# A change to a kernel

A Trainium2 kernel in raw Bass. Each change is traced through the code before it is run; then its result is given, and at the end why.

## The inputs

From the reference program:

~~~python
kernel_name = 'mk_macaron_d1_jaxref_r4_7d5bcb'
_drawn_inputs = setup_inputs
def setup_inputs(seed: int=0):
    np.random.seed(seed)
    _w = jnp.asarray
    def _L0_attn_setup():
        import jax, jax.numpy as jnp
        import numpy as np
        LOCAL_RADIUS = 127
        TOKENS_PER_BLOCK = 16
        NEG = -1000000000.0
        def _concat_3_blocks(x):
            p = jnp.pad(x, [(0, 0), (1, 1), (0, 0), (0, 0), (0, 0)])
            return jnp.concatenate([p[:, :-2], p[:, 1:-1], p[:, 2:]], axis=2)
        def _softmax_with_extra_logit(x, axis=-1):
            m = jnp.maximum(jax.lax.stop_gradient(x.max(axis, keepdims=True)), 0)
            unnorm = jnp.exp(x - m)
            denom = unnorm.sum(axis, keepdims=True) + jnp.exp(-m)
            return unnorm / denom
        key = jax.random.key(seed)
        ks = jax.random.split(key, 5)
        B, L, D, H, dh = (2, 1024, 256, 16, 64)
        return {'x': jax.random.normal(ks[0], (B, L, D), jnp.float32), 'Wq': jax.random.normal(ks[1], (D, H, dh), jnp.float32) * 0.02, 'Wk': jax.random.normal(ks[2], (D, H, dh), jnp.float32) * 0.02, 'Wv': jax.random.normal(ks[3], (D, H, dh), jnp.float32) * 0.02, 'Wo': jax.random.normal(ks[4], (H, dh, D), jnp.float32) * 0.02}
    _L0_attn_in = _L0_attn_setup()
    def _L0_ffn_setup():
        import jax, jax.numpy as jnp
        import numpy as np
        EPS = 1e-08
        def _ternary_linear(x, w):
            alpha = jnp.mean(jnp.abs(w))
            w_t = jnp.sign(w) * (jnp.abs(w) > 0.5 * alpha).astype(w.dtype)
            w_q = w + jax.lax.stop_gradient(w_t - w)
            d = x.shape[-1]
            rms = jnp.sqrt(jnp.sum(x * x, axis=-1, keepdims=True)) / jnp.sqrt(jnp.asarray(d, x.dtype))
            x_norm = x / (rms + EPS)
            return jnp.einsum('bsd,fd->bsf', x_norm, w_q)
        key = jax.random.key(seed)
        k1, k2, k3 = jax.random.split(key, 3)
        d_model, d_ff = (256, 1024)
        B, S = (4, 1024)
        x = jax.random.normal(k1, (B, S, d_model), dtype=jnp.float32)
        w_up = jax.random.normal(k2, (d_ff, d_model), dtype=jnp.float32) * 0.02
        w_down = jax.random.normal(k3, (d_model, d_ff), dtype=jnp.float32) * 0.02
        return {'x': x, 'w_up': w_up, 'w_down': w_down}
    _L0_ffn_in = _L0_ffn_setup()
    _d = {'L0_attn_x': _L0_attn_in['x'], 'L0_attn_Wq': _L0_attn_in['Wq'], 'L0_attn_Wk': _L0_attn_in['Wk'], 'L0_attn_Wv': _L0_attn_in['Wv'], 'L0_attn_Wo': _L0_attn_in['Wo'], 'L0_ffn_w_up': _L0_ffn_in['w_up'], 'L0_ffn_w_down': _L0_ffn_in['w_down']}
    _x0 = _d['L0_attn_x']
    _d['L0_attn_x'] = jax.random.normal(jax.random.fold_in(jax.random.key(seed), 1), (4, 2048, 256), dtype=_x0.dtype)
    del _x0
    return _d
def setup_inputs(seed=0):
    import zlib
    import numpy as np
    out = dict(_drawn_inputs(seed))
    spreads = {}
    factors = {'L0_attn_Wq': 2.959, 'L0_attn_Wk': 3.139}
    for name, (base, spread) in spreads.items():
        noise = np.random.default_rng([zlib.crc32(name.encode()), seed]).standard_normal(out[name].shape)
        drawn = base * np.exp(spread * noise) if base else spread * noise
        out[name] = jnp.asarray(drawn.astype(out[name].dtype))
    for name, factor in factors.items():
        out[name] = (out[name] * factor).astype(out[name].dtype)
    return out
~~~

## The kernel

This version passes the check below. Parts that the changes do not touch are left out, as marked.

~~~python
import concourse.bass as bass
import numpy as np
from concourse import mybir
from contextlib import ExitStack
F32 = mybir.dt.float32
F16 = mybir.dt.float16
BF16 = mybir.dt.bfloat16
I32 = mybir.dt.int32
U16 = mybir.dt.uint16
ALU = mybir.AluOpType
ACT = mybir.ActivationFunctionType
AX_X = mybir.AxisListType.X
# ... lines 13 to 15 left out
P = 128
D = 256
KD = D // P
FF = 1024
NF = FF // P
H, DH = 16, 64
HD = H * DH
NPAIR = H // 2
BATCH, SEQ = 4, 2048
NBLK = BATCH * SEQ // P
BLK_PER_BATCH = SEQ // P
TB = 4
TOK = TB * P
NTILE = NBLK // TB
GROUP = 16
GPB = P // GROUP
LN_EPS = 1e-5
RMS_EPS = 1e-8
NEG = -1.0e30
FRONT, BEHIND = 1, 3
HI, LO = 0, 1
INNER, FIRST, LAST = 0, 1, 2
LEFT, SIDE_TILE, OWN, RIGHT = range(4)
PRELOADED = 2
class Persistent:
    def __init__(self, nc, ctx):
        def sb(name, shape, dt):
            return ctx.enter_context(nc.sbuf_tensor(name, shape, dt))
        self.x = sb("x_resident", [P, FRONT + NBLK + BEHIND, D], F32)
        self.w_up = sb("w_up_ternary_T", [P, KD, FF], F16)
        self.w_down = sb("w_down_ternary_T", [P, NF, D], F16)
# ... lines 47 to 52 left out
        self.group16 = sb("group_one_hot", [P, GPB], F16)
# ... lines 54 to 56 left out
    def block(self, n):
        if isinstance(n, int):
            return self.x[:, FRONT + n, :]
        return self.x[:, bass.ds(n + FRONT, 1), :].rearrange("p a d -> p (a d)")
def prepare(nc, w, x_in, wq, wk, wv, wo, w_up, w_down):
    with ExitStack() as ctx:
        def sb(name, shape, dt):
            return ctx.enter_context(nc.sbuf_tensor(name, shape, dt))
        def sem(name):
            return ctx.enter_context(nc.semaphore(name))
# ... lines 67 to 80 left out
        turned = [ctx.enter_context(nc.psum_tensor(f"turned{i}", [P, 4, P], F16)) for i in range(2)]
        up_loaded, down_loaded = sem("up_loaded"), sem("down_loaded")
        raw_loaded = [sem(f"raw_{n}_loaded") for n in "qkvo"]
        x_loaded = sem("first_x_loaded")
# ... lines 85 to 87 left out
        dve_step, tern_ready = sem("dve_step"), sem("tern_ready")
        inv2_ready, high_ready = sem("inv2_ready"), sem("high_ready")
        turn_done, turn_copied = sem("turn_done"), sem("turn_copied")
        block = ctx.enter_context(nc.Block())
        @block.sync
        def _(sp):
            sp.dma_start(raw_up[:], w_up.rearrange("(c p) d -> p c d", p=P)).then_inc(up_loaded, 16)
            sp.dma_start(raw_down[:], w_down.rearrange("(c p) f -> p c f", p=P)).then_inc(down_loaded, 16)
# ... lines 96 to 101 left out
            first = PRELOADED * TB
            sp.dma_start(w.x[:, FRONT:FRONT + first], x_in.rearrange("b (n p) d -> p (b n) d", p=P)[:, 0:first, :]
                         ).then_inc(x_loaded, 16)
            sp.wait_ge(x_loaded, 16)
        @block.gpsimd
        def _(pool):
            for t in (w.ident32, w.ident16, w.mask):
                nc.gpsimd.memset(t[:], 0.0).then_inc(pool_step, 1)
            nc.gpsimd.memset(w.group16[:], 1.0).then_inc(pool_step, 1)
# ... lines 111 to 114 left out
            nc.gpsimd.affine_select(out=w.group16[:], in_=w.group16[:], compare_op=ALU.is_ge, fill=0.0,
                                    base=0, pattern=[[-GROUP, GPB]], channel_multiplier=1).then_inc(pool_step, 1)
            pool.wait_ge(pool_step, 5)
            nc.gpsimd.affine_select(out=w.group16[:], in_=w.group16[:], compare_op=ALU.is_ge, fill=0.0,
                                    base=GROUP - 1, pattern=[[GROUP, GPB]],
# ... lines 120 to 129 left out
        def _(dve):
            steps = [0]
            def step(ins):
                steps[0] += 1
                ins.then_inc(dve_step, 1)
                dve.wait_ge(dve_step, steps[0])
            nc.vector.memset(w.x[:, 0, :], 0.0)
            nc.vector.memset(w.x[:, FRONT + NBLK:, :], 0.0)
            nc.vector.memset(w.g[:, :, :, BATCH * P:], 0.0)
            dve.wait_ge(up_loaded, 16)
            nc.vector.tensor_reduce(absum[:, 0:1], raw_up[:], AX_XY, ALU.add,
                                    apply_absolute_value=True).then_inc(absum_ready, 1)
            dve.wait_ge(down_loaded, 16)
            nc.vector.tensor_reduce(absum[:, 1:2], raw_down[:], AX_XY, ALU.add,
                                    apply_absolute_value=True).then_inc(absum_ready, 1)
            dve.wait_ge(absum_everywhere, 1)
            nc.vector.tensor_scalar(thr[:], absum_all[:], 1.0 / (FF * D), 0.5, ALU.mult, ALU.mult).then_inc(dve_step, 1)
            step(nc.vector.tensor_scalar(neg_thr[:], absum_all[:], 1.0 / (FF * D), -0.5, ALU.mult, ALU.mult))
            steps[0] += 1
            dve.wait_ge(dve_step, steps[0])
            for n, (src, dst) in enumerate(((raw_up, tern_up), (raw_down, tern_down))):
                flat_in = src[:].rearrange("p a b -> p (a b)")
                flat_out = dst[:].rearrange("p a b -> p (a b)")
                step(nc.vector.tensor_scalar(positive[:], flat_in, neg_thr[:, n:n + 1], None, ALU.is_lt))
                nc.vector.scalar_tensor_tensor(out=flat_out, in0=flat_in, scalar=thr[:, n:n + 1], in1=positive[:],
                                               op0=ALU.is_gt, op1=ALU.subtract).then_inc(tern_ready, 1)
                dve.wait_ge(tern_ready, n + 1)
            for n in range(4):
                dve.wait_ge(raw_loaded[n], 16)
                nc.vector.tensor_reduce(wmax[:, n:n + 1], raw[n][:], AX_X, ALU.max,
                                        apply_absolute_value=True).then_inc(wmax_ready, 1)
            dve.wait_ge(wmax_everywhere, 1)
            step(nc.vector.tensor_scalar(wmax[:], wmax_all[:], 2.0 ** -30, None, ALU.max))
            step(nc.vector.tensor_scalar(pow2[:].bitcast(I32), wmax[:].bitcast(I32), 0x7F800000, None, ALU.bitwise_and))
            nc.vector.tensor_scalar(inv2[:].bitcast(I32), pow2[:].bitcast(I32), -1, 0x7F000000,
                                    ALU.mult, ALU.add).then_inc(inv2_ready, 1)
            dve.wait_ge(inv2_ready, 1)
            step(nc.vector.scalar_tensor_tensor(out=w.qk_scale[:], in0=pow2[:, 0:1], scalar=DH ** -0.5,
                                                in1=pow2[:, 1:2], op0=ALU.mult, op1=ALU.mult))
            nc.vector.tensor_scalar(w.neg_qk_scale[:], w.qk_scale[:], -1.0, None, ALU.mult)
            nc.vector.tensor_tensor(w.vo_scale[:], pow2[:, 2:3], pow2[:, 3:4], ALU.mult)
            for n, dst in enumerate([*w.wqkv, w.wo]):
                flat = dst[:].rearrange("p s a b -> p s (a b)")
                dve.wait_ge(high_ready, n + 1)
                nc.vector.scalar_tensor_tensor(out=flat[:, LO], in0=raw[n][:], scalar=inv2[:, n:n + 1],
                                               in1=flat[:, HI], op0=ALU.mult, op1=ALU.subtract)
        @block.tensor
        def _(pe):
            pe.wait_ge(consts_ready, 7)
            for n in range(8):
                pe.wait_ge(tern_ready, 1 + n // 4)
                if n >= 2:
                    pe.wait_ge(turn_copied, n - 1)
                for j in range(4):
                    m = (4 * n + j) % 16
                    if n < 4:
                        k, f = divmod(m, NF)
                        src = tern_up[:, f, k * P:(k + 1) * P]
                    else:
                        f, k = divmod(m, KD)
                        src = tern_down[:, k, f * P:(f + 1) * P]
                    last = nc.tensor.transpose(turned[n % 2][:, j, :], src, w.ident16[:])
                last.then_inc(turn_done, 1)
        @block.scalar
        def _(act):
            up = w.w_up[:].rearrange("p k f -> p (k f)")
            down = w.w_down[:].rearrange("p f d -> p (f d)")
            for n in range(8):
                act.wait_ge(turn_done, n + 1)
                dst = (up if n < 4 else down)[:, (n % 4) * 512:(n % 4 + 1) * 512]
                nc.scalar.activation(dst, turned[n % 2][:].rearrange("p a b -> p (a b)"),
                                     ACT.Copy).then_inc(turn_copied, 1)
            act.wait_ge(inv2_ready, 1)
            for n, dst in enumerate([*w.wqkv, w.wo]):
                nc.scalar.activation(dst[:, HI].rearrange("p a b -> p (a b)"), raw[n][:], ACT.Copy,
                                     scale=inv2[:, n:n + 1]).then_inc(high_ready, 1)
# ... lines 206 to 211 stand in the diff
        def psum(name, shape, dt=F32):
            return ctx.enter_context(nc.psum_tensor(f"{name}_{tag}", shape, dt))
        def sem(name):
            return ctx.enter_context(nc.semaphore(f"{name}_{tag}"))
        stats = sb("stats", [P, TB, 6], F32)
        mv = sb("mean_var", [P, TB, 2], F32)
        pow_in = sb("pow_in", [P, 2, TB], F32)
        pow_exp = sb("pow_exp", [P, 3, TB], F32)
        pow_out = sb("pow_out", [P, 2, TB], F32)
# ... lines 221 to 234 stand in the diff
        stats2 = sb("stats2", [P, TB, 6], F32)
# ... lines 236 to 580 stand in the diff
    FIRST_ORDER = [SK1, V1, Q0, XTR, Q1, SV1, K0, YT1, K1, OUTP, YT0, V0]
    LAST_ORDER = [V1, Q0, XTR, Q1, K0, YT1, K1, SK0, OUTP, YT0, V0, SV0]
    SIDE_LAST, RIGHT_FIRST, OWN_FIRST = ORDERS = ((LEFT, OWN, RIGHT, SIDE_TILE), (RIGHT, LEFT, OWN, SIDE_TILE),
                                                  (OWN, RIGHT, LEFT, SIDE_TILE))
    MASK_OF = {SIDE_LAST: 0, RIGHT_FIRST: 4, OWN_FIRST: 3}
    PIECES = [[(V1, 0)], [(V1, 1)], [(Q0, 0)], [(Q0, 1)], [(XTR, 0), (Q1, 0)], [(Q1, 1)], [(K0, 0)], [(K0, 1), (YT1, 0)],
              [(K1, 0)], [(K1, 1)], [(OUTP, 0)], [(OUTP, 1)], [(OUTP, 2)], [(OUTP, 3)],
              [(YT0, 0), (V0, 0)], [(V0, 1)]]
    XTR_SLOT = 4
    FIRST_SIDE = {0: SK1, 5: SV1}
    LAST_SIDE = {9: SK0, 15: SV0}
    TURNS = (XTR, YT1, YT0)
    KEYS, QUERIES, VALUES = (K0, K1, SK0, SK1), (Q0, Q1), (V0, V1, SV0, SV1)
    SECOND = (K1, Q1, V1, SK1, SV1, YT1)
    N_PIECES = {k: 1 if k in TURNS else 4 if k == OUTP else 2 for k in range(14)}
    NI = len(PLAIN)
    RING = 4
    SIDE = RING
    U = RING * H
    ROUNDS = BLK_PER_BATCH // RING
    STATS_SLOT, NORM_SLOT = 12, 14
    SCORE_AHEAD, EXP_AHEAD, SPLIT_AHEAD, TURN_AHEAD, PV_LAG = 4, 3, 2, 1, 3
    NBUF = 4
    NPARTS = 6
    CLEARED = 1 + NBUF + NPARTS + 1 + 3
# ... lines 606 to 608 left out
    PRE_ORDER = [kind for kind, _ in PRE]
    PRE_ITEMS = len(PRE)
    with ExitStack() as ctx:
        def sb(name, shape, dt):
            return ctx.enter_context(nc.sbuf_tensor(name, shape, dt))
        def psum(name, shape, dt=F32):
            return ctx.enter_context(nc.psum_tensor(name, shape, dt))
        def sem(name):
            return ctx.enter_context(nc.semaphore(name))
        stats = sb("b_stats", [P, 6], F32)
        mv = sb("b_mean_var", [P, 2], F32)
        var_eps = sb("b_var_eps", [P, 1], F32)
        minus_half = sb("b_minus_half", [P, 1], F32)
        rstd = sb("b_rstd", [P, 1], F32)
        xn = sb("b_x_normed", [P, D], F32)
        xt = [sb(f"b_xT{n}", [P, KD, 2, P], F16) for n in range(2)]
        qs = sb("q_parts", [P, 2, 2, HD], F16)
        kr = sb("k_parts", [P, RING + 1, 2, HD], F16)
        vr = sb("v_parts", [P, RING + 1, 2, HD], F16)
        probs = [sb(f"probs{n}", [P, 4 * P], F32) for n in range(NBUF)]
        parts_of = [sb(f"probs_split{n}", [P, 2, 4 * P], F16) for n in range(NPARTS)]
        pt = [sb(f"probsT{n}", [P, 2 * 4, P], F16) for n in range(NPARTS)]
# ... lines 631 to 636 left out
        yt = sb("yT_parts", [P, 2, NPAIR, P], F16)
        score_ps = [psum(f"score_ps{n}", [P, 4 * P]) for n in range(NBUF)]
        y_ps = [psum(f"y_ps{n}", [P, HD // 2]) for n in range(2)]
        item_ps = [psum(f"item_ps{n}", [P, 4 * P]) for n in range(2)]
        class Events:
            def __init__(self, name, ahead=0):
                self.sem, self.ahead = sem(name), ahead
            def wait(self, eng, n):
                eng.wait_ge(self.sem, n + 1 + self.ahead)
# ... lines 646 to 651 left out
        turned = [sem(f"turned_back{n}") for n in range(NPARTS)]
# ... lines 653 to 658 left out
        dve_step, cleared, half_set = sem("b_dve_step"), sem("b_cleared"), sem("half_set")
        y_cleared = sem("y_cleared")
        block = ctx.enter_context(nc.Block())
        class At:
# ... lines 663 to 686 left out
            def before(self, j):
                return self.items + sum(len(o) for o in self.orders[:j])
            def place(self, j, kind):
# ... lines 690 to 695 left out
                before = sum(n >= len(prefix) for n in banked) if j >= 0 else -1
# ... lines 697 to 714 left out
        def finished(at, j, h):
            side = side_item(at, j, h)
# ... lines 717 to 744 left out
        def mask_of(at, v):
            cols = columns(place_of(at, v))
            first = MASK_OF[order_of(at, v)] * P
            return w.mask[:, first + cols.start:first + cols.stop]
        def tiles_of(at, v):
            j, place = v // H, place_of(at, v)
            slots = {LEFT: (j - 1) % RING, SIDE_TILE: SIDE, OWN: j % RING, RIGHT: (j + 1) % RING}
            tiles = [(t, slots[key]) for t, key in enumerate(order_of(at, v))]
# ... lines 753 to 762 left out
        def half(v):
            return (v % H) // (H // 2)
        @block.sync
        def _(sp):
            def turn_probs(at, v):
                plo_done.wait(sp, at.heads + v)
                pv_done.wait(sp, at.heads + v - NPARTS)
                sp.dma_start_transpose(pt[ring(at, v)][:, turned_tiles(at, v)], flat(at, v)).then_inc(turned[ring(at, v)], 16)
# ... lines 771 to 773 left out
            sp.wait_ge(cleared, CLEARED)
            for n in range(NPARTS):
                sp.dma_start_transpose(pt[n][:], parts_of[n][:].rearrange("p s n -> p (s n)")).then_inc(turned[n], 16)
                sp.wait_ge(turned[n], 16)
# ... lines 778 to 781 left out
            for v in range(TURN_AHEAD - NPARTS, TURN_AHEAD):
                sp.wait_ge(turned[ring(end, v)], turn_count(end, v))
        @block.gpsimd
        def _(pool):
            nc.gpsimd.memset(minus_half[:], -0.5).then_inc(half_set, 1)
            pool.wait_ge(half_set, 1)
            def inverse_deviation(n):
                pool.wait_ge(var_done, n + 1)
                nc.gpsimd.tensor_tensor(rstd[:], var_eps[:], minus_half[:], ALU.pow).then_inc(rstd_done, 1)
            def split_low(at, v):
                cols = columns(place_of(at, v))
                pool.wait_ge(phi_done[v % 4], at.quarters + v // 4 + 1)
                nc.gpsimd.tensor_tensor(parts_of[ring(at, v)][:, LO, low_columns(place_of(at, v))], probs[v % NBUF][:, cols],
                                        parts_of[ring(at, v)][:, HI, cols], ALU.subtract).then_inc(plo_done.sem, 1)
# ... lines 796 to 810 left out
            pool.sem_inc(plo_done.sem, NBUF)
# ... lines 812 to 816 left out
        def _(pe):
            def parts(out, left, right, tiles, n):
                for k in tiles:
                    for m, (a, b) in enumerate(((HI, HI), (HI, LO), (LO, HI))):
                        last = nc.tensor.matmul(out, left(k, a), right(k, b), start=(k == 0 and m == 0),
# ... lines 822 to 825 left out
            def project(kind, bank, source, pieces=(0, 1)):
                c = int(kind in SECOND)
                if kind not in VALUES:
                    wt = w.wqkv[1 if kind in KEYS else 0]
                    for r in range(4):
                        if r // 2 in pieces:
                            cols = slice((4 * c + r) * P, (4 * c + r + 1) * P)
                            last = parts(bank[:, r * P:(r + 1) * P], lambda k, s: wt[:, s, k, cols], source,
                                         range(KD), KD)
                else:
                    cols = slice(512 * c, 512 * c + 512)
                    last = parts(bank[:], source, lambda k, s: w.wqkv[2][:, s, k, cols], pieces, KD)
                if 1 in pieces:
                    last.then_inc(item_done, 1)
            def turn_x(bank, n):
                pe.wait_ge(xn_done, n + 1)
                for k in range(KD):
                    last = nc.tensor.transpose(bank[:, k * P:(k + 1) * P], xn[:, k * P:(k + 1) * P], w.ident32[:])
                last.then_inc(item_done, 1)
            def turn_y(h, e):
                bank = y_ps[h]
                y_done.wait(pe, e)
                for r in range(4):
                    last = nc.tensor.transpose(bank[:, r * P:(r + 1) * P], y[:, r * P:(r + 1) * P], w.ident32[:])
                last.then_inc(item_done, 1)
            def project_out(bank, turned_y, pieces=(0, 1, 2, 3)):
# ... lines 852 to 856 left out
                if 3 in pieces:
                    last.then_inc(item_done, 1)
# ... lines 859 to 887 left out
            def values(at, v):
                j, h = divmod(v, H)
                if h == 0:
                    pe.wait_ge(lo_done, at.before(j))
                if h == H // 2:
                    pe.wait_ge(lo_done, at.item(j, YT1) + 1)
                pe.wait_ge(turned[ring(at, v)], turn_count(at, v))
# ... lines 895 to 901 left out
                last.then_inc(pv_done.sem, 1)
# ... lines 903 to 962 left out
            pe.sem_inc(pv_done.sem, NPARTS + 1 - PV_LAG)
# ... lines 964 to 1192 left out
~~~

## The check

Each version is built for the chip and then run in the instruction-level simulator with its race detector on. The run must end, and the outputs must be finite and agree with the reference within bounds. A version can fail by a data race, a semaphore race, a deadlock, NaN or inf, wrong values, a read of memory that it has not written, or a refusal by the build. The simulator fills memory that was never written with NaN and refuses most reads of bytes that still belong to an earlier tile.

## Change 1, to the kernel above

~~~diff
--- before.py
+++ after.py
@@ -206,6 +206,7 @@
 def ffn_phase(nc, w, x_in=None, out=None):
     first = x_in is not None
     tag = "a" if first else "c"
+    LAG, RING_H = 3, 4
     with ExitStack() as ctx:
         def sb(name, shape, dt):
             return ctx.enter_context(nc.sbuf_tensor(f"{name}_{tag}", shape, dt))
@@ -221,14 +222,13 @@
         rms_eps = sb("rms_eps", [P, TB], F32)
         rms = sb("rms", [P, TB], F32)
         in_scale = sb("in_scale", [P, TB], F32)
-        xn = sb("x_normed", [P, TB, D], F32)
-        xt = [[sb(f"xT{s}{b}", [P, KD, TOK], F16) for b in range(2)] for s in "hl"]
-        h = sb("h", [P, NF, TOK], F32)
-        hs = [[sb(f"h{s}{b}", [P, NF, TOK], F16) for b in range(2)] for s in "hl"]
-        hsq = sb("h_squared", [P, TOK, NF + 1], F32)
-        sqsum = sb("squares_over_tiles", [P, TOK], F32)
-        ones = sb("ones", [P, P], F32)
-        ms = sb("mean_square", [P, TB], F32)
+        xn = [sb(f"x_normed{b}", [P, 2, D], F32) for b in range(2)]
+        xt = [[sb(f"xT{s}{b}", [P, KD, 2 * P], F16) for b in range(2)] for s in "hl"]
+        h = [sb(f"h{b}", [P, FF], F32) for b in range(2)]
+        h_parts = [[sb(f"h{s}{b}", [P, FF], F16) for b in range(RING_H)] for s in "hl"]
+        hT = [[sb(f"hT{s}{b}", [P, NF, P], F16) for b in range(RING_H)] for s in "hl"]
+        squares = sb("squares", [P, FF], F32)
+        ms = [sb(f"mean_square{b}", [P, TB], F32) for b in range(2)]
         h_rms = sb("h_rms", [P, TB], F32)
         h_rms_eps = sb("h_rms_eps", [P, TB], F32)
         out_scale = sb("out_scale", [P, TB], F32)
@@ -236,345 +236,284 @@
         mv2 = sb("mean_var2", [P, TB, 2], F32)
         var_eps2 = sb("var_eps2", [P, TB], F32)
         rstd2 = sb("rstd2", [P, TB], F32)
-        xn2 = sb("x_normed2", [P, TB, D], F32)
-        xn2s = [sb(f"x_normed2{s}", [P, TB, D], F16) for s in "hl"]
-        xT_ps = psum("xT_ps", [P, KD, TOK])
-        h_ps = [psum(f"h_ps{b}", [P, TOK]) for b in range(2)]
+        xn2 = [sb(f"x_normed2{b}", [P, 2, D], F32) for b in range(2)]
+        group32 = sb("group_one_hot32", [P, GPB], F32)
+        xT_ps = psum("xT_ps", [P, KD, 2 * P])
+        h_ps = [psum(f"h_ps{b}", [P, FF]) for b in range(2)]
         y_ps = psum("y_ps", [P, TB, D])
-        s_ps = psum("s_ps", [P, TB, P])
         g_ps = psum("g_ps", [P, KD, TB * GPB])
-        x_loaded = [sem(f"x_loaded{b}") for b in range(2)]
-        const_ready = sem("const_ready")
+        x_loaded = [sem(f"x_loaded{b}") for b in range(8)] if first else []
+        const_ready, group_ready = sem("const_ready"), sem("group_ready")
         dve_step = sem("dve_step")
         var_ready, rstd_ready, xn_ready = sem("var_ready"), sem("rstd_ready"), sem("xn_ready")
         turned, xhi_ready, xlo_ready = sem("turned"), sem("xhi_ready"), sem("xlo_ready")
         up_done, gelu_done, hhi_ready, hlo_ready = sem("up_done"), sem("gelu_done"), sem("hhi_ready"), sem("hlo_ready")
-        sq_done, half_summed, sqsum_ready, s_done = sem("sq_done"), sem("half_summed"), sem("sqsum_ready"), sem("s_done")
-        rms_step, h_rms_step = sem("rms_step"), sem("h_rms_step")
-        ms_ready, h_rms_ready, down_done, y_added = sem("ms_ready"), sem("h_rms_ready"), sem("down_done"), sem("y_added")
+        h_turned = [[sem(f"h{s}_turned{b}") for b in range(RING_H)] for s in "hl"]
+        sq_done, rms_step, h_rms_step = sem("sq_done"), sem("rms_step"), sem("h_rms_step")
+        h_rms_ready, down_done, y_added = sem("h_rms_ready"), sem("down_done"), sem("y_added")
         var2_ready, rstd2_ready, xn2_ready = sem("var2_ready"), sem("rstd2_ready"), sem("xn2_ready")
-        xn2hi_ready, xn2lo_ready = sem("xn2hi_ready"), sem("xn2lo_ready")
-        g_done, g_copied, stored = sem("g_done"), sem("g_copied"), sem("stored")
-        passed = sem("passed")
-        def separate(eng):
-            eng.sem_inc(passed, 1)
+        side_done, g_copied, stored = sem("side_done"), sem("g_copied"), sem("stored")
         block = ctx.enter_context(nc.Block())
-        def tiles(eng, step):
-            step(0, 0)
-            step(1, 1)
-            with eng.Fori(1, NTILE // 2 - 1) as pair:
-                step(pair * 2, 0)
-                step(pair * 2 + 1, 1)
-            for t in range(NTILE - 2, NTILE + (2 if first else 1)):
-                step(t, t % 2)
-        def known(t):
-            return isinstance(t, int)
+        STEPS = range(NBLK + (9 if first else 4))
         @block.sync
         def _(sp):
             if first:
                 src = x_in.rearrange("b (n p) d -> p (b n) d", p=P)
-                def load(t, b):
-                    if not known(t) or t >= PRELOADED + 2:
-                        sp.wait_ge(x_loaded[b], (t - b) * 8 - 16)
-                        separate(sp)
-                    dst = w.x[:, FRONT + t * TB:FRONT + (t + 1) * TB, :] if known(t) else w.x[:, bass.ds(t * TB + FRONT, TB), :]
-                    s = src[:, t * TB:(t + 1) * TB, :] if known(t) else src[:, bass.ds(t * TB, TB), :]
-                    sp.dma_start(dst, s).then_inc(x_loaded[b], 16)
-                load(2, 0)
-                load(3, 1)
-                with sp.Fori(2, NTILE // 2) as pair:
-                    load(pair * 2, 0)
-                    load(pair * 2 + 1, 1)
+                def load(n):
+                    sp.dma_start(w.x[:, FRONT + n:FRONT + n + 1, :], src[:, n:n + 1, :]).then_inc(x_loaded[n % 8], 16)
+            def turn_h(n, s, ready):
+                sp.wait_ge(ready, n + 1)
+                if n >= RING_H and s == HI:
+                    sp.wait_ge(down_done, n - RING_H + 1)
+                sp.dma_start_transpose(hT[s][n % RING_H][:], h_parts[s][n % RING_H][:]).then_inc(h_turned[s][n % RING_H], 16)
             if out is not None:
                 dst = out.rearrange("b (n p) d -> p (b n) d", p=P)
-                with sp.Fori(0, NTILE) as t:
-                    sp.wait_ge(y_added, t * TB + TB)
-                    separate(sp)
-                    sp.dma_start(dst[:, bass.ds(t * TB, TB), :],
-                                 w.x[:, bass.ds(t * TB + FRONT, TB), :]).then_inc(stored, 16)
-                sp.wait_ge(stored, 16 * NTILE)
+                def store(n):
+                    sp.wait_ge(y_added, n + 1)
+                    sp.dma_start(dst[:, n:n + 1, :], w.x[:, FRONT + n:FRONT + n + 1, :]).then_inc(stored, 16)
+            ahead = PRELOADED * TB + 4
+            if first:
+                for n in range(PRELOADED * TB, ahead):
+                    load(n)
+            for n in range(NBLK):
+                turn_h(n, HI, hhi_ready)
+                turn_h(n, LO, hlo_ready)
+                if first and n + ahead < NBLK:
+                    load(n + ahead)
+                if out is not None and n >= 6:
+                    store(n - 6)
+            if out is not None:
+                for n in range(NBLK - 6, NBLK):
+                    store(n)
+                sp.wait_ge(stored, 16 * NBLK)
+            for s in (HI, LO):
+                for b in range(RING_H):
+                    sp.wait_ge(h_turned[s][b], 16 * (NBLK // RING_H))
         @block.gpsimd
         def _(pool):
-            nc.gpsimd.memset(ones[:], 1.0).then_inc(const_ready, 1)
             nc.gpsimd.memset(pow_exp[:, 0], -0.5).then_inc(const_ready, 1)
             nc.gpsimd.memset(pow_exp[:, 1:], 0.5).then_inc(const_ready, 1)
-            pool.wait_ge(const_ready, 3)
+            pool.wait_ge(const_ready, 2)
             def rstd(t):
                 pool.wait_ge(var_ready, t + 1)
                 nc.gpsimd.tensor_tensor(pow_out[:], pow_in[:], pow_exp[:, 1:], ALU.pow).then_inc(rms_step, 1)
                 pool.wait_ge(rms_step, 2 * t + 1)
-                separate(pool)
                 nc.gpsimd.tensor_scalar(rms_eps[:], pow_out[:, 0], RMS_EPS, None, ALU.mult).then_inc(rms_step, 1)
                 pool.wait_ge(rms_step, 2 * t + 2)
                 nc.gpsimd.tensor_tensor(rms[:], rms_eps[:], pow_out[:, 1], ALU.add).then_inc(rstd_ready, 1)
-            def h_lo(t, b, c):
-                pool.wait_ge(hhi_ready, t * 4 + c + 1)
-                if not known(t) or t >= 2:
-                    pool.wait_ge(down_done, (t - 1) * TB)
-                f = slice(2 * c, 2 * c + 2)
-                nc.gpsimd.tensor_tensor(hs[LO][b][:, f], h[:, f], hs[HI][b][:, f],
-                                        ALU.subtract).then_inc(hlo_ready, 1)
-            def step(t, b):
-                busy = not known(t) or t < NTILE
-                earlier = first and (not known(t) or t >= 2)
-                if known(t) and t == 0:
-                    if first:
-                        pool.sem_inc(xn2lo_ready, 1)
-                    rstd(0)
-                if earlier:
-                    pool.wait_ge(var2_ready, t - 1)
-                    nc.gpsimd.tensor_tensor(rstd2[:], var_eps2[:], pow_exp[:, 0], ALU.pow).then_inc(rstd2_ready, 1)
-                if not known(t) or t + 1 < NTILE:
+            def hidden_rms(t):
+                pool.wait_ge(sq_done, TB * t + TB)
+                nc.gpsimd.tensor_tensor(h_rms[:], ms[t % 2][:], pow_exp[:, 1], ALU.pow).then_inc(h_rms_step, 1)
+                pool.wait_ge(h_rms_step, t + 1)
+                nc.gpsimd.tensor_scalar(h_rms_eps[:], h_rms[:], 2 * RMS_EPS, None, ALU.add).then_inc(h_rms_ready, 1)
+            def rstd_second(t):
+                pool.wait_ge(var2_ready, t + 1)
+                nc.gpsimd.tensor_tensor(rstd2[:], var_eps2[:], pow_exp[:, 0], ALU.pow).then_inc(rstd2_ready, 1)
+            rstd(0)
+            for t in range(NTILE + 1):
+                if t >= 1:
+                    hidden_rms(t - 1)
+                if t + 1 < NTILE:
                     rstd(t + 1)
-                if busy:
-                    h_lo(t, b, 0)
-                    h_lo(t, b, 1)
-                if not known(t) or 1 <= t <= NTILE:
-                    pool.wait_ge(ms_ready, t)
-                    nc.gpsimd.tensor_tensor(h_rms[:], ms[:], pow_exp[:, 1], ALU.pow).then_inc(h_rms_step, 1)
-                    pool.wait_ge(h_rms_step, t)
-                    separate(pool)
-                    nc.gpsimd.tensor_scalar(h_rms_eps[:], h_rms[:], 2 * RMS_EPS, None, ALU.add).then_inc(h_rms_ready, 1)
-                if earlier:
-                    pool.wait_ge(xn2hi_ready, t - 1)
-                    pool.wait_ge(g_done, t - 1)
-                    nc.gpsimd.tensor_tensor(xn2s[LO][:], xn2[:], xn2s[HI][:], ALU.subtract).then_inc(xn2lo_ready, 1)
-                if busy:
-                    h_lo(t, b, 2)
-                    h_lo(t, b, 3)
-            tiles(pool, step)
+                if first and t >= 1:
+                    rstd_second(t - 1)
         @block.vector
         def _(dve):
-            count = {"base": 0, "n": 0}
+            done = [0]
             def step_of(ins):
-                count["n"] += 1
+                done[0] += 1
                 ins.then_inc(dve_step, 1)
-                dve.wait_ge(dve_step, count["base"] + count["n"])
-            def normalise_begin(t, b):
-                if first and (not known(t) or t >= PRELOADED):
-                    dve.wait_ge(x_loaded[b], (t - b) * 8)
-                    separate(dve)
+                dve.wait_ge(dve_step, done[0])
+            def normalise_begin(t):
+                if first and t >= PRELOADED:
+                    for n in range(TB * t, TB * t + TB):
+                        dve.wait_ge(x_loaded[n % 8], (n // 8) * 16)
                 for c in range(TB):
-                    last = nc.vector.bn_stats(stats[:, c], blk(t, c))
+                    last = nc.vector.bn_stats(stats[:, c], w.block(TB * t + c))
                 step_of(last)
-                separate(dve)
                 for c in range(TB):
                     last = nc.vector.bn_aggr(mv[:, c], stats[:, c])
                 step_of(last)
                 nc.vector.tensor_scalar(pow_in[:, 0], mv[:, :, 1], LN_EPS, None, ALU.add)
                 nc.vector.tensor_scalar(pow_in[:, 1], mv[:, :, 1], 0.0, None, ALU.max).then_inc(var_ready, 1)
-            def blk(t, c):
-                return w.block(t * TB + c)
-            def normalise_end(t):
-                dve.wait_ge(rstd_ready, t + 1)
-                step_of(nc.vector.reciprocal(in_scale[:], rms[:]))
-                if not known(t) or t >= 1:
-                    dve.wait_ge(turned, t * 2)
-                for c in range(TB):
-                    nc.vector.tensor_scalar(xn[:, c], blk(t, c), mv[:, c, 0:1], in_scale[:, c:c + 1],
+            def normalise_end(p):
+                t, half = divmod(p, 2)
+                if half == 0:
+                    dve.wait_ge(rstd_ready, t + 1)
+                    step_of(nc.vector.reciprocal(in_scale[:], rms[:]))
+                if p >= 2:
+                    dve.wait_ge(turned, p - 1)
+                for c in (2 * half, 2 * half + 1):
+                    nc.vector.tensor_scalar(xn[half][:, c % 2], w.block(TB * t + c), mv[:, c, 0:1], in_scale[:, c:c + 1],
                                             ALU.subtract, ALU.mult).then_inc(xn_ready, 1)
-            def x_lo(t, b):
-                for k in range(KD):
-                    dve.wait_ge(xhi_ready, t * 2 + k + 1)
-                    nc.vector.tensor_tensor(xt[LO][b][:, k], xT_ps[:, k], xt[HI][b][:, k],
-                                            ALU.subtract).then_inc(xlo_ready, 1)
-            def sum_first_half(t):
-                dve.wait_ge(sq_done, t * 4 + 2)
-                nc.vector.tensor_reduce(hsq[:, :, NF], hsq[:, :, 0:NF // 2], AX_X, ALU.add).then_inc(half_summed, 1)
-            def sum_second_half(t):
-                dve.wait_ge(sq_done, t * 4 + 4)
-                dve.wait_ge(half_summed, t + 1)
-                if not known(t) or t >= 1:
-                    dve.wait_ge(s_done, t)
-                nc.vector.tensor_reduce(sqsum[:], hsq[:, :, NF // 2:], AX_X, ALU.add).then_inc(sqsum_ready, 1)
-            def mean_square(t):
-                dve.wait_ge(s_done, t + 1)
-                nc.vector.tensor_scalar(ms[:], s_ps[:, :, 0], 4.0 / FF, None, ALU.mult).then_inc(ms_ready, 1)
+            def x_lo(p):
+                dve.wait_ge(xhi_ready, p + 1)
+                nc.vector.tensor_tensor(xt[LO][p % 2][:], xT_ps[:], xt[HI][p % 2][:], ALU.subtract).then_inc(xlo_ready, 1)
+            def h_lo(n):
+                dve.wait_ge(hhi_ready, n + 1)
+                if n >= RING_H:
+                    dve.wait_ge(h_turned[LO][n % RING_H], 16 * (n // RING_H))
+                nc.vector.tensor_tensor(h_parts[LO][n % RING_H][:], h[n % 2][:], h_parts[HI][n % RING_H][:],
+                                        ALU.subtract).then_inc(hlo_ready, 1)
             def output_scale(t):
                 dve.wait_ge(h_rms_ready, t + 1)
                 step_of(nc.vector.reciprocal(out_scale[:], h_rms_eps[:]))
-            def add_output(t, pair):
-                dve.wait_ge(down_done, t * TB + 2 * pair + 2)
-                for c in (2 * pair, 2 * pair + 1):
-                    nc.vector.scalar_tensor_tensor(out=blk(t, c), in0=y_ps[:, c], scalar=out_scale[:, c:c + 1],
-                                                   in1=blk(t, c), op0=ALU.mult, op1=ALU.add).then_inc(y_added, 1)
+            def add_output(n):
+                dve.wait_ge(down_done, n + 1)
+                nc.vector.scalar_tensor_tensor(out=w.block(n), in0=y_ps[:, n % TB], scalar=out_scale[:, n % TB:n % TB + 1],
+                                               in1=w.block(n), op0=ALU.mult, op1=ALU.add).then_inc(y_added, 1)
             def second_begin(t):
-                dve.wait_ge(y_added, t * TB + TB)
-                separate(dve)
+                dve.wait_ge(y_added, TB * t + TB)
                 for c in range(TB):
-                    last = nc.vector.bn_stats(stats2[:, c], blk(t, c))
+                    last = nc.vector.bn_stats(stats2[:, c], w.block(TB * t + c))
                 step_of(last)
-                separate(dve)
                 for c in range(TB):
                     last = nc.vector.bn_aggr(mv2[:, c], stats2[:, c])
                 step_of(last)
                 nc.vector.tensor_scalar(var_eps2[:], mv2[:, :, 1], LN_EPS, None, ALU.add).then_inc(var2_ready, 1)
-            def second_end(t):
-                dve.wait_ge(rstd2_ready, t + 1)
-                dve.wait_ge(xn2lo_ready, t + 1)
-                for c in range(TB):
-                    nc.vector.tensor_scalar(xn2[:, c], blk(t, c), mv2[:, c, 0:1], rstd2[:, c:c + 1],
+            def second_end(p):
+                t, half = divmod(p, 2)
+                if half == 0:
+                    dve.wait_ge(rstd2_ready, t + 1)
+                if p >= 2:
+                    dve.wait_ge(side_done, p - 1)
+                for c in (2 * half, 2 * half + 1):
+                    nc.vector.tensor_scalar(xn2[half][:, c % 2], w.block(TB * t + c), mv2[:, c, 0:1], rstd2[:, c:c + 1],
                                             ALU.subtract, ALU.mult).then_inc(xn2_ready, 1)
-            def g_split(t):
-                dve.wait_ge(g_done, t + 2)
-                at = (slice(t * TB * GPB, (t + 1) * TB * GPB) if known(t) else bass.ds(t * (TB * GPB), TB * GPB))
+            def side_split(t):
+                dve.wait_ge(side_done, 2 * t + 2)
+                at = slice(t * TB * GPB, (t + 1) * TB * GPB)
                 step_of(nc.vector.tensor_copy(w.g[:, :, HI, at], g_ps[:]))
                 nc.vector.tensor_tensor(w.g[:, :, LO, at], g_ps[:], w.g[:, :, HI, at],
                                         ALU.subtract).then_inc(g_copied, 1)
-            def step(t, b):
-                busy = not known(t) or t < NTILE
-                more = not known(t) or t + 1 < NTILE
-                behind = not known(t) or 1 <= t <= NTILE
-                earlier = first and (not known(t) or t >= 2)
-                if known(t) and t == 0:
-                    if first:
-                        dve.sem_inc(g_copied, 1)
-                    normalise_begin(0, 0)
-                    normalise_end(0)
-                    x_lo(0, 0)
-                if behind and not more:
-                    sum_second_half(t - 1)
-                if earlier:
-                    second_begin(t - 2)
-                if more:
-                    normalise_begin(t + 1, 1 - b)
-                if behind and more:
-                    sum_second_half(t - 1)
-                if earlier:
-                    second_end(t - 2)
-                if more:
-                    normalise_end(t + 1)
-                if behind:
-                    mean_square(t - 1)
-                if busy:
-                    sum_first_half(t)
-                if behind:
-                    output_scale(t - 1)
-                    add_output(t - 1, 0)
-                if more:
-                    x_lo(t + 1, 1 - b)
-                if behind:
-                    add_output(t - 1, 1)
-                if earlier:
-                    g_split(t - 2)
-            per_round = 2 * (7 if first else 4)
-            step(0, 0)
-            step(1, 1)
-            before = count["n"]
-            with dve.Fori(1, NTILE // 2 - 1) as pair:
-                count["base"], count["n"] = (pair - 1) * per_round + before, 0
-                step(pair * 2, 0)
-                step(pair * 2 + 1, 1)
-                assert count["n"] == per_round
-            count["base"], count["n"] = before + per_round * (NTILE // 2 - 2), 0
-            for t in range(NTILE - 2, NTILE + (2 if first else 1)):
-                step(t, t % 2)
+            nc.vector.tensor_copy(group32[:], w.group16[:]).then_inc(group_ready, 1)
+            normalise_begin(0)
+            normalise_end(0)
+            normalise_end(1)
+            x_lo(0)
+            for n in STEPS:
+                t, i = divmod(n, TB)
+                more = t + 1 < NTILE
+                behind = 1 <= t <= NTILE
+                earlier = first and 2 <= t < NTILE + 2
+                if i == 0:
+                    if more:
+                        normalise_begin(t + 1)
+                    if t < NTILE:
+                        x_lo(2 * t + 1)
+                    if first and t >= 3:
+                        side_split(t - 3)
+                if i == 1:
+                    if behind:
+                        output_scale(t - 1)
+                        add_output(TB * (t - 1))
+                        add_output(TB * (t - 1) + 1)
+                    if more:
+                        normalise_end(2 * (t + 1))
+                    if earlier:
+                        second_end(2 * (t - 2))
+                if i == 2:
+                    if behind:
+                        add_output(TB * (t - 1) + 2)
+                    if more:
+                        normalise_end(2 * (t + 1) + 1)
+                    if earlier:
+                        second_end(2 * (t - 2) + 1)
+                if i == 3:
+                    if behind:
+                        add_output(TB * (t - 1) + 3)
+                    if more:
+                        x_lo(2 * (t + 1))
+                    if first and behind:
+                        second_begin(t - 1)
+                if n < NBLK:
+                    h_lo(n)
         @block.tensor
         def _(pe):
-            def turn(t):
-                for k in range(KD):
-                    if not known(t) or t >= 1:
-                        pe.wait_ge(xlo_ready, t * 2)
-                    for c in range(TB):
-                        pe.wait_ge(xn_ready, t * TB + c + 1)
-                        last = nc.tensor.transpose(xT_ps[:, k, c * P:(c + 1) * P], xn[:, c, k * P:(k + 1) * P],
+            def turn(p):
+                if p >= 1:
+                    pe.wait_ge(xlo_ready, p)
+                for c in range(2):
+                    pe.wait_ge(xn_ready, 2 * p + c + 1)
+                    for k in range(KD):
+                        last = nc.tensor.transpose(xT_ps[:, k, c * P:(c + 1) * P], xn[p % 2][:, c, k * P:(k + 1) * P],
                                                    w.ident32[:])
-                    last.then_inc(turned, 1)
-            def up(t, b, pair):
-                if pair == 0:
-                    pe.wait_ge(xlo_ready, t * 2 + 2)
-                for f in (2 * pair, 2 * pair + 1):
-                    if not (known(t) and t == 0 and f < 2):
-                        pe.wait_ge(gelu_done, t * NF + f - 1)
-                    n = 0
+                last.then_inc(turned, 1)
+            def up(n):
+                pe.wait_ge(xlo_ready, n // 2 + 1)
+                if n >= 2:
+                    pe.wait_ge(gelu_done, n - 1)
+                tok = slice((n % 2) * P, (n % 2) * P + P)
+                for half in range(2):
+                    f = slice(half * (FF // 2), (half + 1) * (FF // 2))
                     for k in range(KD):
                         for s in (HI, LO):
-                            last = nc.tensor.matmul(h_ps[f % 2][:], w.w_up[:, k, f * P:(f + 1) * P], xt[s][b][:, k],
-                                                    start=(n == 0), stop=(n == 2 * KD - 1))
-                            n += 1
-                    last.then_inc(up_done, 1)
-            def square_sums(t):
-                pe.wait_ge(sqsum_ready, t + 1)
-                if not known(t) or t >= 1:
-                    pe.wait_ge(ms_ready, t)
-                for c in range(TB):
-                    last = nc.tensor.matmul(s_ps[:, c], sqsum[:, c * P:(c + 1) * P], ones[:], start=True, stop=True)
-                last.then_inc(s_done, 1)
-            def down(t, b, c):
-                if not known(t) or t >= 1:
-                    pe.wait_ge(y_added, t * TB - TB + (2 if c < 2 else 4))
-                n = 0
-                for f in range(NF):
-                    if c == 0 and f % 2 == 0:
-                        pe.wait_ge(hlo_ready, t * 4 + f // 2 + 1)
-                    for s in (HI, LO):
-                        last = nc.tensor.matmul(y_ps[:, c], hs[s][b][:, f, c * P:(c + 1) * P], w.w_down[:, f],
-                                                start=(n == 0), stop=(n == 2 * NF - 1))
-                        n += 1
+                            last = nc.tensor.matmul(h_ps[n % 2][:, f], xt[s][(n // 2) % 2][:, k, tok], w.w_up[:, k, f],
+                                                    start=(k == 0 and s == HI), stop=(k == KD - 1 and s == LO))
+                last.then_inc(up_done, 1)
+            def down(n):
+                if n >= TB:
+                    pe.wait_ge(y_added, n - TB + 1)
+                for s in (HI, LO):
+                    pe.wait_ge(h_turned[s][n % RING_H], 16 * (n // RING_H + 1))
+                    for f in range(NF):
+                        last = nc.tensor.matmul(y_ps[:, n % TB], hT[s][n % RING_H][:, f], w.w_down[:, f],
+                                                start=(s == HI and f == 0), stop=(s == LO and f == NF - 1))
                 last.then_inc(down_done, 1)
-            def side(t):
-                pe.wait_ge(xn2lo_ready, t + 2)
-                pe.wait_ge(g_copied, t + 1)
+            def side(p):
+                t, half = divmod(p, 2)
+                pe.wait_ge(xn2_ready, 2 * p + 2)
+                if half == 0 and t >= 1:
+                    pe.wait_ge(g_copied, t)
                 for k in range(KD):
-                    for c in range(TB):
-                        for s in (HI, LO):
-                            last = nc.tensor.matmul(g_ps[:, k, c * GPB:(c + 1) * GPB],
-                                                    xn2s[s][:, c, k * P:(k + 1) * P], w.group16[:],
-                                                    start=(s == HI), stop=(s == LO))
-                last.then_inc(g_done, 1)
-            def step(t, b):
-                if known(t) and t == 0:
-                    if first:
-                        pe.sem_inc(g_done, 1)
-                    pe.wait_ge(const_ready, 1)
-                    turn(0)
-                for pair in range(4):
-                    if not known(t) or t < NTILE:
-                        up(t, b, pair)
-                    if not known(t) or 1 <= t <= NTILE:
-                        if pair == 2:
-                            square_sums(t - 1)
-                        down(t - 1, 1 - b, pair)
-                    if pair == 2 and (not known(t) or t + 1 < NTILE):
-                        turn(t + 1)
-                if first and (not known(t) or t >= 2):
-                    side(t - 2)
-            tiles(pe, step)
+                    for c in (2 * half, 2 * half + 1):
+                        last = nc.tensor.matmul(g_ps[:, k, c * GPB:(c + 1) * GPB], xn2[half][:, c % 2, k * P:(k + 1) * P],
+                                                group32[:], start=True, stop=True)
+                last.then_inc(side_done, 1)
+            pe.wait_ge(group_ready, 1)
+            turn(0)
+            for n in STEPS:
+                t, i = divmod(n, TB)
+                if n < NBLK:
+                    up(n)
+                if n == 0:
+                    turn(1)
+                if 0 <= n - LAG < NBLK:
+                    down(n - LAG)
+                if i >= 2 and t + 1 < NTILE:
+                    turn(2 * (t + 1) + i - 2)
+                if first and i >= 2 and 2 <= t < NTILE + 2:
+                    side(2 * (t - 2) + i - 2)
         @block.scalar
         def _(act):
-            def x_hi(t, b):
-                for k in range(KD):
-                    act.wait_ge(turned, t * 2 + k + 1)
-                    if not known(t) or t >= 2:
-                        act.wait_ge(up_done, (t - 1) * NF)
-                    nc.scalar.activation(xt[HI][b][:, k], xT_ps[:, k], ACT.Copy).then_inc(xhi_ready, 1)
-            def hidden(t, b, pair):
-                for f in (2 * pair, 2 * pair + 1):
-                    act.wait_ge(up_done, t * NF + f + 1)
-                    if not known(t) or t >= 1:
-                        act.wait_ge(hlo_ready, t * 4 - 4 + pair + 1)
-                    nc.scalar.activation(h[:, f], h_ps[f % 2][:], ACT.Gelu).then_inc(gelu_done, 1)
-                both = slice(2 * pair, 2 * pair + 2)
-                act.wait_ge(gelu_done, t * NF + 2 * pair + 2)
-                if not known(t) or t >= 2:
-                    act.wait_ge(down_done, (t - 1) * TB)
-                nc.scalar.activation(hs[HI][b][:, both], h[:, both], ACT.Copy).then_inc(hhi_ready, 1)
-                if not known(t) or t >= 1:
-                    act.wait_ge(half_summed if pair < 2 else sqsum_ready, t)
-                nc.scalar.activation(hsq[:, :, both].rearrange("p n f -> p f n"), h[:, both], ACT.Square).then_inc(sq_done, 1)
-            def step(t, b):
-                if known(t) and t == 0:
-                    x_hi(0, 0)
-                for pair in range(4):
-                    if pair == 3 and (not known(t) or t + 1 < NTILE):
-                        x_hi(t + 1, 1 - b)
-                    if not known(t) or t < NTILE:
-                        hidden(t, b, pair)
-                    if pair == 1 and first and (not known(t) or t >= 2):
-                        act.wait_ge(xn2_ready, (t - 1) * TB)
-                        act.wait_ge(g_done, t - 1)
-                        nc.scalar.activation(xn2s[HI][:], xn2[:], ACT.Copy).then_inc(xn2hi_ready, 1)
-            tiles(act, step)
+            def x_hi(p):
+                act.wait_ge(turned, p + 1)
+                if p >= 2:
+                    act.wait_ge(up_done, 2 * p - 2)
+                nc.scalar.activation(xt[HI][p % 2][:], xT_ps[:], ACT.Copy).then_inc(xhi_ready, 1)
+            def hidden(n):
+                act.wait_ge(up_done, n + 1)
+                if n >= 2:
+                    act.wait_ge(hlo_ready, n - 1)
+                nc.scalar.activation(h[n % 2][:], h_ps[n % 2][:], ACT.Gelu).then_inc(gelu_done, 1)
+                act.wait_ge(gelu_done, n + 1)
+                if n >= RING_H:
+                    act.wait_ge(h_turned[HI][n % RING_H], 16 * (n // RING_H))
+                nc.scalar.activation(h_parts[HI][n % RING_H][:], h[n % 2][:], ACT.Copy).then_inc(hhi_ready, 1)
+                t, c = divmod(n, TB)
+                if n >= 1:
+                    act.wait_ge(sq_done, n)
+                nc.scalar.activation(squares[:], h[n % 2][:], ACT.Square, scale=2.0 * FF ** -0.5,
+                                     accum_out=ms[t % 2][:, c:c + 1]).then_inc(sq_done, 1)
+            x_hi(0)
+            for n in STEPS:
+                t, i = divmod(n, TB)
+                if n < NBLK:
+                    hidden(n)
+                if n == 0:
+                    x_hi(1)
+                if i >= 2 and t + 1 < NTILE:
+                    x_hi(2 * (t + 1) + i - 2)
 def attention_phase(nc, w):
     V1, Q0, XTR, Q1, K0, YT1, K1, OUTP, YT0, V0 = PLAIN = range(10)
     SK0, SK1, SV0, SV1 = range(10, 14)
~~~

### Trace

1. The diff, hunk by hunk.
   - Header: adds `LAG, RING_H = 3, 4`.
   - Buffers: `xn`, `xt`, `h`, `xn2` become smaller double buffers. `h_parts` and `hT` are rings of 4 per part. `squares`, two `ms` and `group32` are new; `hsq`, `sqsum`, `ones`, `xn2s` go.
   - PSUM: `xT_ps` [P,2,256], two `h_ps` [P,1024], `y_ps` [P,4,256], `g_ps` [P,2,32]; `s_ps` goes.
   - Semaphores: eight `x_loaded`, eight `h_turned`, `group_ready`, `side_done`; several go.
   - SP: static loads, DMA transposes of h, per-block stores.
   - Pool: only the powers remain. DVE: low parts, adds, second norm. PE: tokens become the output partitions. ACT: per-block Gelu, copy, Square with `accum_out`.

2. Space. The old large buffers were about 88.5 KiB per partition: 4+8+16+32+18+2+0.5+4+4. The new ones are 4+4+8+16+16+4+4 = 56 KiB. PSUM is 2 KiB + 4 + 4 + 4 + 0.25, or 1+2+2+2+1 = 8 banks. Each `h_ps` half is 512 fp32, one bank, so the matmuls are legal. Everything fits.

3. Layout. `dma_start_transpose(hT[s][..][:], h_parts[s][..][:])` turns fp16 [128,1024] into [128,8,128], the shape used for `pt[n]`. `hT[:, f]` then has ff on partitions, matching `w.w_down[:, f]`. `up` has xt tokens as lhsT and `w.w_up[:, k, f]` as rhs, giving tokens by ff. The scale `2.0 * FF ** -0.5` squared is 4/FF, the old factor. Values agree.

4. Could two loads share a semaphore in flight? load(16) is issued by SP at n=4, after `hlo_ready` 5. DVE at n=4 runs `normalise_begin(2)`, waiting `x_loaded[0]` >= 16, before `h_lo(4)`. In general load(m) follows h_lo(m-12), and block m-8 was waited for at step 4*((m-12)//4). Closed for m=63 too.

5. The h ring. ACT's HI write n=4 waits `h_turned[HI][0]` >= 16 and, through `hlo_ready` >= 3, h_lo(0). DVE's LO write waits `h_turned[LO][0]` >= 16. SP's transpose 4 waits `down_done` >= 1, and down(0) waited for both parts at 16. The next increments on those semaphores follow hhi 5 and hlo 5, so no wait sees a foreign increment. For n=63 the values are 240 for the writers and 256 for PE.

6. The x path. turn(p) waits `xlo_ready` p, so `xT_ps` (one bank) has been read. x_lo follows x_hi by `xhi_ready`, so ACT and DVE do not meet there. x_hi(2) waits `up_done` 2, covering both readers of `xt[..][0]`. `normalise_end(2)` waits `turned` 1. Start-up: x_lo(1) needs x_hi(1), which needs turn(1), which needs x_lo(0); no cycle.

7. Deadlock over the lag. At DVE step 4t+1 add(4t-3) needs down(4t-3), at PE step 4t. down(4t) at PE step 4t+3 needs add(4t-4), at DVE step 4t+1. turn(2t+3) at PE step 4t+3 needs x_lo(2t+2) at DVE 4t+3, whose earlier add(4t-1) needs PE step 4t+2. Pool at t=1 has hidden_rms(0), rstd(2), rstd_second(0), each satisfied by DVE step 7 or earlier. The last: add(63) at n=67 in both phases, side_split(15) at n=72. No cycle.

8. Statistics. Pool's next `h_rms_eps` write needs `sq_done` 4t+4; ACT's Square(4t+3) lies behind `hlo_ready` 4t+2, hence h_lo(4t+1), after output_scale(t-1). `ms[t%2]` is reused at 4t+8, behind h_lo(4t+6), after output_scale(t) observed `h_rms_ready` t+1. `mv2` is rewritten at 4t+3, after second_end of the earlier tile. `group32` is copied before `group_ready`, which PE awaits. `g_ps` is guarded by `g_copied` and `side_done`. All closed.

9. Banks of `y_ps`. One block is 256 fp32, 1 KiB, so slots 0 and 1 share bank A and slots 2 and 3 share bank B. The old code waited in pairs: `y_added, t * TB - TB + (2 if c < 2 else 4)` and `down_done, t * TB + 2 * pair + 2`. The new lines are `pe.wait_ge(y_added, n - TB + 1)` and `dve.wait_ge(down_done, n + 1)`. May DVE read slot 2 while PE writes slot 3?
   - Take t=1. At DVE step 6, `add_output(2)` waits `down_done` >= 3 and reads slot 2, bank B.
   - PE order: step 5 is up(5), down(2); step 6 is up(6), down(3). down(3) writes slot 3, bank B.
   - Does anything before DVE's add(2) imply down(3) done? The latest DVE wait tied to PE is h_lo(5) through `hhi_ready` 6, gelu(5), `up_done` 6. That is before down(2). `normalise_end(2)` and x_lo(1) rest on earlier turns. Nothing covers down(3).
   - Does anything hold down(3) until add(2) is done? Its `y_added` wait is skipped since n < 4; `h_turned[s][3]` needs h_lo(3), DVE step 3. up(6) needs gelu(4). At t=2, down(7) waits `y_added` 4, not add(6), which is count 7. No.
   So the two are unordered.

10. Is the overlap only theoretical? up(6) needs just gelu(4), while DVE's add(2) comes behind gelu(5), the copy and h_lo(5). PE can therefore be in down(3)'s 16 matmuls just as DVE passes `down_done` 3. The same pattern holds for add(4t-4) against down(4t-3) in bank A: h_lo(4t) rests on up(4t), which precedes down(4t-3) on PE.

11. The other direction: down(4t) in slot 0 waits only for add(4t-4), while add(4t-3) reads slot 1. For most tiles PE's turn at step 4t+2 waits `xn_ready` from normalise_end, issued after that add. In the second phase at t=15 there is neither a turn nor a side, so down(60) against add(57) has only `y_added` 57. Another uncovered pair.

12. Does sharing only the bank matter? The Trainium skill's PSUM page says that two engines on the same bank and quadrant at once raise a collision even at disjoint columns, with no arbitration, and that PSUM is to be guarded by bank rather than by address. Both accesses cover all 128 partitions, so every quadrant is shared.

13. Weighing. Loads, rings, layouts, counts and space close. The PSUM bank pair of step 9 has no ordering in either direction, first met at blocks 0 and 1 (add(0) against down(1)) or 2 and 3, and recurs in each tile. The bytes are disjoint, so values would stay finite and right if bank sharing went unreported; that is the only room for a pass. The forecast is a race by PSUM bank conflict on `y_ps`.

Verdict before the run: it fails with a data race (chance of passing: 25 in 100).

### Result

The version failed with a data race.

~~~text
PsumBankConflict: PSUM bank conflict (core 0): DVE READ(y_ps_a) and the earlier PE WRITE(y_ps_a) both use PSUM bank 5, partitions 0-31, and nothing orders them: the earlier instruction is PE instruction #120 and engine DVE is only synchronized with PE instructions through #104.
Prior Instruction I-2109 :  PE Matmult out=[dt.float32@y_ps_a_set+256:[[1024, 128], [1, 256]]] in=[dt.float16@w_down_ternary_T_set+1792:[[2048, 128], [1, 256]], dt.float16@hTl1_a_set+896:[[1024, 128], [1, 128]]] start_tensor_calc=False stop_tensor_calc=True tile_size=(128, 128) tile_position=(0, 0)  update:S[down_done_a]++1
Current Instruction I-891 : DVE TensorScalarPtr wait:S[down_done_a]>=1 out=[dt.float32@x_resident_set+256:[[17408, 128], [1, 256]]] in=[dt.float32@y_ps_a_set:[[1024, 128], [1, 256]], dt.float32@out_scale_a_set:[[4, 128], [1, 1]], dt.float32@x_resident_set+256:[[17408, 128], [1, 256]]] op0=AluOpType.mult reverse0=False op1=AluOpType.add reverse1=False apply_transpose=False is_tensor_scalar_addr=False is_scalar_tensor_tensor=True is_tensor_tensor_scan=False negate_second_output=False  update:S[y_added_a]++1
~~~

## Trying a fix

Step 9 found it: add(0), waiting `down_done` >= 1, reads slot 0 while down(1) writes `y_ps_a_set+256`, slot 1 of bank 5. PE #105 to #120 are down(1)'s 16 matmuls. Both waits must cover the pair of blocks sharing a bank, step 11's direction included.

~~~diff
--- before.py
+++ after.py
@@ -360,5 +360,5 @@
                 step_of(nc.vector.reciprocal(out_scale[:], h_rms_eps[:]))
             def add_output(n):
-                dve.wait_ge(down_done, n + 1)
+                dve.wait_ge(down_done, n - n % 2 + 2)
                 nc.vector.scalar_tensor_tensor(out=w.block(n), in0=y_ps[:, n % TB], scalar=out_scale[:, n % TB:n % TB + 1],
                                                in1=w.block(n), op0=ALU.mult, op1=ALU.add).then_inc(y_added, 1)
@@ -454,5 +454,5 @@
             def down(n):
                 if n >= TB:
-                    pe.wait_ge(y_added, n - TB + 1)
+                    pe.wait_ge(y_added, n - n % 2 - TB + 2)
                 for s in (HI, LO):
                     pe.wait_ge(h_turned[s][n % RING_H], 16 * (n // RING_H + 1))
~~~

Each bank is now read only after both its downs, and rewritten only after both its adds. The risk is a deadlock: add(4t-2) at DVE step 4t+2 needs down(4t-1) at PE step 4t+2, which needs up(4t+2) and h_lo(4t-1), both resting on earlier DVE steps. down(4t) needs add(4t-3), at DVE step 4t+1. The last pair closes at PE step 66. No buffer grows; a hidden second fault is the remaining doubt. Chance of passing: 85 in 100.

The patched version failed with a data race.

~~~text
RaceCondition: Single-core race (core 0)
WRITE(out_scale_c) without proper synchronization with prior op READ(out_scale_c) which is DVE instruction #4730, but this WRITE is only synchronized with DVE instructions through #4729.
Prior Instruction I-53789 : DVE TensorScalarPtr wait:S[down_done_c]>=60 out=[dt.float32@x_resident_set+15104:[[17408, 128], [1, 256]]] in=[dt.float32@y_ps_c_set+512:[[1024, 128], [1, 256]], dt.float32@out_scale_c_set+2:[[4, 128], [1, 1]], dt.float32@x_resident_set+15104:[[17408, 128], [1, 256]]] op0=AluOpType.mult reverse0=False op1=AluOpType.add reverse1=False apply_transpose=False is_tensor_scalar_addr=False is_scalar_tensor_tensor=True is_tensor_tensor_scan=False negate_second_output=False  update:S[y_added_c]++1
[cut]
~~~

### A second try, on top of the first

The `y_ps` fault is gone; a second one, which it hid, shows in phase c. The prior DVE #4730 is add(58): block 58, `out_scale_c_set+2`, `down_done_c` >= 60. The write, whose instruction is cut off, is output_scale(15)'s reciprocal at step 65. DVE knows its own work only through #4729, h_lo(61): `h_rms_ready` 16 rests on Square(63), and hidden(63) waits `hlo_ready` 62. add(58) and add(59), at steps 62 and 63, come later and nobody reports them. Earlier tiles are covered by `normalise_begin` or x_lo(31); phase a has `second_begin`'s `y_added` wait. The change dropped that cover in the tail. `output_scale` has to wait for the previous tile's adds itself.

~~~diff
--- before.py
+++ after.py
@@ -358,4 +358,6 @@
             def output_scale(t):
                 dve.wait_ge(h_rms_ready, t + 1)
+                if t >= 1:
+                    dve.wait_ge(y_added, TB * t)
                 step_of(nc.vector.reciprocal(out_scale[:], h_rms_eps[:]))
             def add_output(n):
~~~

Before output_scale(15), DVE waits `y_added` 60, so add(56) to add(59) are complete when the reciprocal writes. All earlier tiles get the same order. Those adds are issued before the wait and their downs rest on earlier DVE work, so no cycle arises; later increments follow the wait in DVE order. After step 65 only the last tile's adds, paired downs and stores remain, each guarded. An unseen third fault is the remaining doubt. Chance of passing: 88 in 100.

The patched version passed the check.

The pass bears out the three waits together, two changed and one added; the patched version was not run on a chip. It cures both faults: the paired waits order each `y_ps` bank in both directions, and the wait in `output_scale` orders each rewrite of `out_scale`. The wait in `down` was not tested apart from the one in `add_output`. It gives up overlap between `down` and `add_output` inside a pair; the rings, transposes and token layout stay.

## Why change 1 failed

The rule for `y_ps` is in the first message and on the Trainium skill's PSUM page: two engines may not use one bank and quadrant at once, disjoint columns included. Before the change `t * TB + 2 * pair + 2` on DVE and `(2 if c < 2 else 4)` on PE waited by pairs, which are the slots of one bank. By that page a chip would be harmed if the two accesses met in time: error status 1004, and colliding reads mostly return wrong data.

The rule for `out_scale` is that the check lets a DVE instruction such as this reciprocal overwrite what an earlier DVE instruction read only once that read is known to be complete. Program order on DVE does not count. The second message shows that the check refuses this rewrite; it does not show harm on a chip, so the wait in `output_scale` is shown only to satisfy the check. The old kernel had this through `sqsum_ready`: `sum_second_half(t)` follows the adds of tile t-1, PE waits for it, and `mean_square(t)` waits `s_done` ahead of `output_scale(t)`. The change removed that chain.

This kernel on a chip: not run.

The trace in hindsight. Step 9 decided the first failure on add(2) against down(3); the reported pair, add(0) against down(1), is in the pattern of step 10 and is named in step 13.

Step 8 is false in "All closed": it never takes up the rewrite of `out_scale`, and in the second phase nothing ordered that of `output_scale(15)` after add(58) and add(59). Step 13's verdict still foresaw the first failure, which hid this one.

Step 10 is false in "up(6) needs just gelu(4)": up(6) also waits `xlo_ready` 4, which is x_lo(3) at DVE step 4. That is still before add(2), so the finding stands.

Step 11's reverse pair, down(60) against add(57), was not run to a message. The patched version lacks it: down(60) there waits `y_added` 58.

To carry over. When waits on a PSUM tile are made finer, from pairs of slots to single slots, compute how many slots share a 2 KiB bank. Then check that any two accesses by different engines to one bank and quadrant, two reads included, are ordered in one direction or the other. When a chain of semaphores is removed, check in the last tiles too which rewrites by the same engine it had ordered.
